# A change to a kernel

A Trainium2 kernel in raw Bass. Each change is traced through the code before it is run; then its result is given, and at the end why.

## The inputs

From the reference program:

~~~python
kernel_name = 'mk_cond_resid_d4_seqx_r4_c012d0'
~~~

The reference program's inputs, by name, type and shape:

~~~text
x: float32 [64, 64, 512]
itok_B_0_15: int32 [64]
itok_B_0_6: int32 [64]
itok_Bx257_0_4111: int32 [64, 257]
itok_B_37_3939: int32 [64]
itok_B_0_7: int32 [64]
fside_8xS_0: float32 [8, 64]
L0_cond_W: float32 [16, 512, 512]
L0_cond_b: float32 [16, 512]
L1_cond_W: float32 [512, 512]
L1_cond_A: float32 [8, 16, 512]
L1_cond_Bm: float32 [8, 512, 16]
L1_cond_scalings: float32 [8]
L2_cond_Wq: float32 [512, 512]
L2_cond_Wk: float32 [256, 512]
L2_cond_Wv: float32 [256, 512]
L2_cond_Wo: float32 [512, 512]
L2_cond_q_norm_scale: float32 [64]
L2_cond_k_norm_scale: float32 [64]
L2_cond_k_blocks: float32 [4112, 4, 16, 64]
L2_cond_v_blocks: float32 [4112, 4, 16, 64]
L3_cond_weights: float32 [8, 64, 64]
~~~

## The kernel

This version passes the check below. Parts that the changes do not touch are left out, as marked.

~~~python
import concourse.bass as bass
from concourse import mybir
from contextlib import ExitStack
F32 = mybir.dt.float32
F32R = mybir.dt.float32r
I32 = mybir.dt.int32
ALU = mybir.AluOpType
ACT = mybir.ActivationFunctionType
AX = mybir.AxisListType
NB, T, D = 64, 64, 512
P = 128
DC = D // P
NP = NB // 2
NE, NA, RANK, NS = 16, 8, 16, 8
H, G, HD = 8, 4, 64
GP = G // 2
BLK, NSLOT, NBLK = 16, 257, 4112
WIN = 256
NK = WIN + T
KVD = 2 * G * HD
WSLOT = (WIN + T) // BLK + 1
NWIN = 254
RUNS = T // BLK + 1
NRUN = NB * RUNS
PREP_STEP = NP - 8
EPS = 1e-6
NONE = 60000
BIG = float(2.0 ** 100)
NEGLEN = WIN + WSLOT * BLK
BITS = 9
ROWLEN = NK + 2 ** BITS
def build(nc, a):
    ctx = ExitStack()
    with ctx:
        def sb(name, shape, dt=F32, scope=ctx):
            return scope.enter_context(nc.sbuf_tensor(name, shape, dt))
        def sem(name):
            return ctx.enter_context(nc.semaphore(name))
        new_rows = nc.dram_tensor("new_rows", (NB * T, KVD), F32).ap()
        x2_dram = nc.dram_tensor("x2_dram", (NP, P, D), F32).ap()
        q_dram = nc.dram_tensor("q_dram", (NB, P, GP * P), F32).ap()
        writer = nc.dram_tensor("writer", (NBLK, BLK), I32).ap()
        tok_dram = nc.dram_tensor("tok_dram", (NB, RUNS * BLK), F32).ap()
        blk_dram = nc.dram_tensor("blk_dram", (NB, RUNS), F32).ap()
        ident = sb("ident", [P, P])
        band = sb("band", [P, NK])
        neg_iota = sb("neg_iota", [P, NK])
        gains = sb("gains", [P, 2, 4, 32])
        gain_in = sb("gain_in", [P, 2, HD])
        ids_sb = sb("ids_sb", [1, 3, NB], I32)
        lora_mask = sb("lora_mask", [P, NB])
        neg_half = sb("neg_half", [P, 12])
        thr = sb("thr", [P, NB])
        idx = sb("idx", [P, NB, 5], I32)
        scol = sb("scol", [P, 24])
        icol = sb("icol", [P, 16], I32)
        kvl_row = sb("kvl_row", [P, NB], I32)
        ad_row = sb("ad_row", [P, NB], I32)
        fcols = sb("fcols", [P, 12])
        mrow = sb("mrow", [P, RUNS * BLK])
        run_row = sb("run_row", [P, NRUN])
        win_i = sb("win_i", [P, 2, WSLOT], I32)
        win_f = sb("win_f", [P, 2, WSLOT])
        tok1 = sb("tok1", [P, RUNS * BLK])
        tmp1 = sb("tmp1", [P, RUNS * BLK])
        blk_row = sb("blk_row", [P, NRUN])
        same = sb("same", [P, 3, NRUN])
        later = sb("later", [P, NRUN])
        merged = sb("merged", [P, 3, BLK])
        merged2 = sb("merged2", [P, 3, BLK])
        merged_i = sb("merged_i", [P, 3, BLK], I32)
        run_col = sb("run_col", [P, 3])
        cnt = sb("cnt", [P, 3])
        wr_idx = sb("wr_idx", [P, 3], I32)
        table_i = sb("table_i", [P, WSLOT, BLK], I32)
        rows = [sb(f"rows{i}", [P, ROWLEN]) for i in range(2)]
        shifted = sb("shifted", [P, ROWLEN])
        bits = sb("bits", [P, BITS])
        none_i = sb("none_i", [P, NBLK * BLK // P], I32)
        ring = sb("ring", [P, 4, DC * D])
        xt = sb("xt", [P, 2, DC, P])
        x_in = sb("x_in", [P, 2, D])
        bias_in = sb("bias_in", [P, 2, D])
        cs = sb("cs", [P, 2, P])
        xb = x_in
        x1 = sb("x1", [P, 2, D])
        xam = sb("xam", [P, 2, P])
        x2 = sb("x2", [P, 2, D])
        sq = sb("sq", [P, 12, HD])
        ss = sb("ss", [P, 2, 12])
        rms = sb("rms", [P, 2, 12])
        tab = sb("tab", [P, 2, 2, 4, 32])
        rot_a = sb("rot_a", [P, 12, HD])
        rot_b = sb("rot_b", [P, 12, HD])
        rot = sb("rot", [P, 12, HD])
        q_rot = sb("q_rot", [P, 2, D])
        kv_out = sb("kv_out", [P, 2, KVD])
        q_t = sb("q_t", [P, 2, 2, DC, T])
        stage = sb("stage", [P, DC * (2 * D + KVD)])
        w1_stage = stage[:, 0:DC * D].rearrange("p (c n) -> p c n", c=DC)
        wqkv_stage = stage[:, DC * D:].rearrange("p (c n) -> p c n", c=DC)
        wo_stage = w1_stage
        tok_row = stage[:, 0:NRUN * BLK].rearrange("p (r o) -> p r o", o=BLK)
        with ExitStack() as first:
            w1_hi, w1_lo = (sb(n, [P, DC, D], F32R, first) for n in ("w1_hi", "w1_lo"))
            wqkv_hi, wqkv_lo = (sb(n, [P, DC, D + KVD], F32R, first) for n in ("wqkv_hi", "wqkv_lo"))
            lora_a = sb("lora_a", [P, DC, P], F32, first)
            lora_b = sb("lora_b", [P, D], F32, first)
            x1t = sb("x1t", [P, DC, P], F32, first)
            x1t_hi, x1t_lo, x2t_hi, x2t_lo = (sb(n, [P, DC, P], F32R, first) for n in ("x1t_hi", "x1t_lo", "x2t_hi", "x2t_lo"))
        q_in = sb("q_in", [P, 4, GP, P])
        wo_hi, wo_lo = (sb(n, [P, DC, D], F32R) for n in ("wo_hi", "wo_lo"))
        kt = sb("kt", [P, 2, GP, NK])
        big = sb("big", [P, 2 * 2 * G * NK])
        sm = big[:, 0:2 * G * NK].rearrange("p (s g n) -> p s g n", s=2, g=G)
        prob = big[:, 2 * G * NK:].rearrange("p (s g n) -> p s g n", s=2, g=G)
        mask = sb("mask", [P, 2, NK])
        neg_max = sb("neg_max", [P, 2, G])
        row_sum = sb("row_sum", [P, 2, G])
        recip = sb("recip", [P, 2, G])
        pt = sb("pt", [P, 2, 2, 2, P])
        pt2 = sb("pt2", [T, 2, 2, P])
        ot_hi, ot_lo = (sb(n, [P, 2, DC, P], F32R) for n in ("ot_hi", "ot_lo"))
        x2_in, x3, x4 = x_in, bias_in, x1
        bd = sb("bd", [P, 2, P])
        sbias = sb("sbias", [P, 2, 1])
        idx_now = sb("idx_now", [P, 4, 5], I32)
        kv = ring[:, :, 0:3 * KVD].rearrange("p s (c n) -> p s c n", c=3)
        ps = [ctx.enter_context(nc.psum_tensor(f"ps{i}", [P, 512], F32)) for i in range(8)]
        ps_l0, ps_t2, ps_t3, ps_t1, ps_q, ps_kv, ps_la, ps_l1 = ps
        ps_s, ps_kt, ps_pt, ps_pt2, ps_o, ps_x = ps[0:2], ps[2], ps[3:5], ps[5], ps[6], ps[7]
        ld_ids, ld_small, ld_w1, ld_wqkv, ld_late, ld_wo = (sem(n) for n in (
            "ld_ids", "ld_small", "ld_w1", "ld_wqkv", "ld_late", "ld_wo"))
        cols_i, win_idx_ready, win_loaded = sem("cols_i"), sem("win_idx_ready"), sem("win_loaded")
        dv = sem("dv")
# ... lines 136 to 156 left out
        idx_copied = sem("idx_copied")
        g_old = [sem(f"g_old{i}") for i in range(4)]
        g_new = [sem(f"g_new{i}") for i in range(4)]
        s_done, kt_done, pt_done, pv_done = sem("s_done"), sem("kt_done"), sem("pt_done"), sem("pv_done")
# ... lines 161 to 166 left out
        SMALL_DMAS = 10
        IN_DMAS = 6
        PAIR_DMAS = 5
        def loop(eng, step, slots, first, end, last):
            for n in range(first):
                step(n, n // slots, n % slots)
            with eng.Fori(first // slots, last // slots) as j:
                for s in range(slots):
                    step(j * slots + s, j, s)
            for n in range(last, end):
                step(n, n // slots, n % slots)
        def on(n, lag, count):
            return not isinstance(n, int) or 0 <= n - lag < count
        def wait(eng, semaphore, value):
            if not isinstance(value, int) or value > 0:
                eng.wait_ge(semaphore, value)
        waits_passed = {"pool": sem("pool_waits_passed"), "dve": sem("dve_waits_passed")}
        def wait_alone(eng, name, semaphore, value):
            wait(eng, semaphore, value)
            if not isinstance(value, int):
                eng.sem_inc(waits_passed[name], 1)
        block = ctx.enter_context(nc.Block())
        @block.sync
        def _(sp):
# ... lines 191 to 202 left out
            def load_in(k, j, s):
                wait(sp, l0_done, k - 1)
                wait(sp, x1_ready, k - 1)
                wait(sp, tab_ready, k - 1)
                sp.dma_start(xt[:, s, :, :], a["xt"][bass.ds(k, 1)].rearrange("o p c t -> (o p) c t")).then_inc(ld_in[s], 16)
                sp.dma_start(x_in[:, s, :], a["x"][bass.ds(k, 1)].rearrange("o p d -> (o p) d")).then_inc(ld_in[s], 16)
                for h in range(2):
                    e = sp.value_load(ids_sb[0:1, 0, bass.ds(k * 2 + h, 1)], min_val=0, max_val=NE - 1)
                    sp.dma_start(ring[:, 2 * s + h, :], a["w0"][bass.ds(e, 1)].rearrange("o p n -> (o p) n")).then_inc(
                        ld_w0[2 * s + h], 16)
                    sp.dma_start(bias_in[T * h:T * h + T, s, :], a["b0"][bass.ds(e, 1)].rearrange(
                        "o d -> (o d)").partition_broadcast(T)).then_inc(ld_in[s], 16)
                    p0 = sp.value_load(ids_sb[0:1, 2, bass.ds(k * 2 + h, 1)], min_val=0, max_val=NSLOT * BLK - T)
                    sp.dma_start(cs[T * h:T * h + T, s, :], a["rope"][bass.ds(p0, T), :]).then_inc(ld_in[s], 16)
            load_in(0, 0, 0)
            sp.dma_start(ident[:, :], a["ident"]).then_inc(ld_w1, 16)
# ... lines 219 to 225 left out
            def phase_one(k, j, s):
                if on(k, 0, NP):
                    load_in(k, j, s)
                if on(k, 3, NP):
                    t = (s + 1) % 2
                    sp.wait_ge(x2_ready, k - 2)
                    sp.dma_start(x2_dram[bass.ds(k - 3, 1)].rearrange("o p d -> (o p) d"), x2[:, t, :]).then_inc(st_x2[t], 16)
                if on(k, 4, NP):
                    sp.wait_ge(rot_ready, k - 3)
                    sp.wait_ge(sqv_ready, k - 3)
                    sp.dma_start(new_rows[bass.ds((k - 4) * P, P), :], kv_out[:, s, :]).then_inc(st_kv[s], 16)
            for k in range(2, 4):
                phase_one(k, k // 2, k % 2)
# ... lines 239 to 262 left out
            def load_queries(b, s):
                wait(sp, s_done, b * G - 3 * G if not isinstance(b, int) or b >= 4 else 0)
                sp.dma_start(q_in[:, s, :, :].rearrange("p g m -> p (g m)"),
                             q_dram[bass.ds(b, 1)].rearrange("o p n -> (o p) n")).then_inc(ld_q[s], 16)
            for b in range(2):
                load_queries(b, b)
            def phase_two(b, j, s):
                if on(b, -2, NB):
                    load_queries(b + 2, (s + 2) % 4)
                if s % 2 == 0 and on(b, 6, NB):
                    k, t = (b // 2 if isinstance(b, int) else j * 2 + s // 2) - 3, 1 - s // 2
                    sp.wait_ge(x4_ready, k + 1)
                    sp.dma_start(a["out"][bass.ds(k, 1)].rearrange("o p d -> (o p) d"), x4[:, t, :]).then_inc(st_out[t], 16)
                if s % 2 == 0 and on(b, 2, NB):
                    k, t = (b // 2 if isinstance(b, int) else j * 2 + s // 2) - 1, 1 - s // 2
                    wait(sp, x4_ready, k - 1)
                    sp.dma_start(x2_in[:, t, :], x2_dram[bass.ds(k, 1)].rearrange("o p d -> (o p) d")).then_inc(ld_pair[t], 16)
                    for h in range(2):
                        u = sp.value_load(ids_sb[0:1, 1, bass.ds(k * 2 + h, 1)], min_val=0, max_val=NS - 1)
                        sp.dma_start(bd[T * h:T * h + T, t, T * h:T * h + T],
                                     a["w3"][bass.ds(u, 1)].rearrange("o c d -> (o c) d")).then_inc(ld_pair[t], 16)
                        sp.dma_start(sbias[T * h:T * h + T, t, :],
                                     a["b3"][bass.ds(u, 1)].rearrange("o d n -> (o d) n")).then_inc(ld_pair[t], 16)
            loop(sp, phase_two, 4, 8, NB + 6, NB - 4)
            for t in range(2):
                sp.wait_ge(st_out[t], NP // 2 * 16)
                sp.wait_ge(st_kv[t], NP // 2 * 16)
            sp.wait_ge(writer_stored, 48)
            sp.wait_ge(none_stored, 16)
        @block.gpsimd
        def _(pool):
            nc.gpsimd.memset(none_i[:, :], NONE).then_inc(pool_set, 1)
            nc.gpsimd.memset(neg_half[:, :], -0.5).then_inc(pool_set, 1)
            pool.wait_ge(win_idx_ready, 1)
            for w in range(2):
                pool.indirect_dma_start(out=win_i[:, w, :], out_offset=None, in_=a["windows"],
                                        in_offset=bass.IndirectOffsetOnAxis(ap=icol[:, 4 + w:5 + w], axis=0)).then_inc(win_loaded, 16)
            def store_writers():
                pool.wait_ge(none_stored, 16)
                pool.wait_ge(merged_ready, 1)
                for m in range(3):
                    n = P if m < 2 else NB
                    pool.indirect_dma_start(out=writer, out_offset=bass.IndirectOffsetOnAxis(ap=wr_idx[0:n, m:m + 1], axis=0),
                                            in_=merged_i[0:n, m, :], in_offset=None,
                                            bounds_check=NBLK - 1, oob_is_err=False).then_inc(writer_stored, 16)
            def load_writers(w0, w1):
                pool.wait_ge(writer_stored, 48)
                for w in range(w0, w1):
                    pool.indirect_dma_start(out=table_i[:, w, :], out_offset=None, in_=writer,
                                            in_offset=bass.IndirectOffsetOnAxis(ap=win_i[:, 0, w:w + 1], axis=0)).then_inc(
                                                table_loaded, 16)
            def sum_x_bias(k, j, s):
                pool.wait_ge(ld_in[s], IN_DMAS * 16 * (j + 1))
                nc.gpsimd.tensor_tensor(xb[:, s, :], x_in[:, s, :], bias_in[:, s, :], ALU.add).then_inc(xb_ready, 1)
            def split_wqkv():
                pool.wait_ge(w_hi_ready, 2)
                nc.gpsimd.tensor_tensor(wqkv_lo[:, :, :], wqkv_stage, wqkv_hi[:, :, :].bitcast(F32), ALU.subtract).then_inc(wqkv_lo_ready, 1)
            SIDE = {0: split_wqkv, PREP_STEP + 3: store_writers}
            for n in range(3):
                SIDE[PREP_STEP + 4 + n] = lambda n=n: load_writers(7 * n, 7 * n + 7)
            def phase_one(k, j, s):
                if on(k, 2, NP):
                    pool.wait_ge(ss_ready, k - 1)
                    nc.gpsimd.tensor_tensor(rms[:, s, :], ss[:, s, :], neg_half[:, :], ALU.pow).then_inc(rms_ready, 1)
                    pool.wait_ge(ab_ready, k - 1)
                    wait(pool, rot_ready, k - 2)
                    nc.gpsimd.tensor_tensor(rot[:, :, :], rot_a[:, :, :], rot_b[:, :, :], ALU.add).then_inc(rot_sum, 1)
                    pool.wait_ge(rot_sum, k - 1)
                    pool.wait_ge(rms_ready, k - 1)
                    wait(pool, t3_done, k - 3)
                    wait(pool, st_kv[s], 16 * (j - 1))
                    nc.gpsimd.tensor_tensor(q_rot[:, s, :].rearrange("p (g d) -> p g d", d=HD), rot[:, 0:8, :],
                                            rms[:, s, 0:8].unsqueeze(2).to_broadcast([P, 8, HD]), ALU.mult)
                    nc.gpsimd.tensor_tensor(kv_out[:, s, 0:256].rearrange("p (g d) -> p g d", d=HD), rot[:, 8:12, :],
                                            rms[:, s, 8:12].unsqueeze(2).to_broadcast([P, 4, HD]), ALU.mult).then_inc(rot_ready, 1)
                if on(k, -1, NP):
                    sum_x_bias(k + 1, j + s, 1 - s)
                if on(k, 0, NP):
                    wait(pool, ab_ready, k - 1)
                    nc.gpsimd.tensor_tensor(tab[:, s, :, :, :].rearrange("p w f n -> p w (f n)"),
                                            gains[:, :, :, :].rearrange("p w f n -> p w (f n)"),
                                            cs[:, s, :].unsqueeze(1).to_broadcast([P, 2, P]), ALU.mult).then_inc(tab_ready, 1)
                if isinstance(k, int) and k in SIDE:
                    SIDE[k]()
            sum_x_bias(0, 0, 0)
            pool.wait_ge(gains_ready, 1)
            loop(pool, phase_one, 2, 4, NP + 2, PREP_STEP)
            pool.wait_ge(idx_ready, 1)
            pool.wait_ge(l0_done, NP)
            pool.wait_ge(h_done, NP)
            pool.wait_ge(qkv_done, NP)
            nc.gpsimd.memset(bd[:, :, :], 0.0).then_inc(pool_set, 1)
            def gather_old(b, j, s):
                wait_alone(pool, "pool", pv_done, 2 * b - 6 if not isinstance(b, int) or b >= 4 else 0)
                nc.gpsimd.tensor_copy(idx_now[:, s, :], idx[:, bass.ds(b, 1), :].rearrange("p o n -> p (o n)")).then_inc(idx_copied, 1)
                wait_alone(pool, "pool", idx_copied, b + 1)
                for c in range(2):
                    pool.indirect_dma_start(out=kv[:, s, c, :], out_offset=None, in_=a["kvrows"],
                                            in_offset=bass.IndirectOffsetOnAxis(ap=idx_now[:, s, c:c + 1], axis=0)).then_inc(g_old[s], 16)
            def gather_new(b, j, s):
                pool.indirect_dma_start(out=kv[0:T, s, 2, :], out_offset=None, in_=new_rows,
                                        in_offset=bass.IndirectOffsetOnAxis(ap=idx_now[0:T, s, 4:5], axis=0)).then_inc(g_new[s], 16)
                wait_alone(pool, "pool", g_old[s], 32 * (j + 1))
                for c in range(2):
                    pool.indirect_dma_start(out=kv[:, s, c, :], out_offset=None, in_=new_rows,
                                            in_offset=bass.IndirectOffsetOnAxis(ap=idx_now[:, s, 2 + c:3 + c], axis=0),
                                            bounds_check=NB * T - 1, oob_is_err=False).then_inc(g_new[s], 16)
            gather_old(0, 0, 0)
            gather_old(1, 0, 1)
            for s in range(2):
                pool.wait_ge(st_kv[s], NP // 2 * 16)
            gather_new(0, 0, 0)
            gather_new(1, 0, 1)
            def phase_two(b, j, s):
                gather_old(b, j, s)
                gather_new(b, j, s)
            for b in range(2, 4):
                phase_two(b, 0, b)
            with pool.Fori(1, NB // 4) as j:
                for s in range(4):
                    phase_two(j * 4 + s, j, s)
        @block.tensor
        def _(pe):
            def phase_one(k, j, s):
                r = 1 - s
                if on(k, 0, NP):
                    pe.wait_ge(ld_in[s], IN_DMAS * 16 * (j + 1))
                    pe.wait_ge(ld_w0[2 * s], 16 * (j + 1))
                    pe.wait_ge(ld_w0[2 * s + 1], 16 * (j + 1))
                    wait(pe, x1_ready, k)
                    for c in range(DC):
                        for h in range(2):
                            last = nc.tensor.matmul(ps_l0[T * h:T * h + T, :], xt[:, s, c, T * h:T * h + T],
                                                    ring[:, 2 * s + h, c * D:(c + 1) * D], start=(c == 0), stop=(c == DC - 1))
                    last.then_inc(l0_done, 1)
                if on(k, 1, NP):
                    pe.wait_ge(x2_ready, k)
                    wait(pe, x2lo_ready, k - 1)
                    for c in range(DC):
                        last = nc.tensor.transpose(ps_t2[:, c * P:(c + 1) * P], x2[:, r, c * P:(c + 1) * P], ident[:, :])
                    last.then_inc(t2_done, 1)
                if isinstance(k, int) and k == NP:
                    pe.wait_ge(rows_ready, 1)
                    pe.wait_ge(x1hi_ready, NP)
                    for c in range(3):
                        n = P if c < 2 else T
                        last = nc.tensor.transpose(ps_t1[0:n, c * P:(c + 1) * P], rows[1][:, c * P:c * P + n], ident[:, :])
                    last.then_inc(idx_t, 1)
                if on(k, 2, NP):
                    pe.wait_ge(rot_ready, k - 1)
                    wait(pe, qt_ready, k - 2)
                    for c in range(DC):
                        last = nc.tensor.transpose(ps_t3[:, c * P:(c + 1) * P], q_rot[:, s, c * P:(c + 1) * P], ident[:, :])
                    last.then_inc(t3_done, 1)
                if on(k, 0, NP):
                    pe.wait_ge(x1_ready, k + 1)
                    wait(pe, x1hi_ready, k)
                    if isinstance(k, int) and k == 0:
                        pe.wait_ge(ld_w1, 4 * 16)
                    for c in range(DC):
                        last = nc.tensor.transpose(ps_t1[:, c * P:(c + 1) * P], x1[:, s, c * P:(c + 1) * P], ident[:, :])
                    last.then_inc(t1_done, 1)
                if on(k, 1, NP):
                    pe.wait_ge(x2hi_ready, k)
                    wait(pe, ab_ready, k - 1)
                    wait(pe, sqv_ready, k - 1)
                    if isinstance(k, int) and k == 1:
                        pe.wait_ge(w_hi_ready, 2)
                    for ps_out, n0 in ((ps_q, 0), (ps_kv, D)):
                        for c in range(DC):
                            nc.tensor.matmul(ps_out[:, :], x2t_hi[:, c, :], wqkv_hi[:, c, n0:n0 + D], start=(c == 0), stop=False)
                    pe.wait_ge(x2lo_ready, k)
                    if isinstance(k, int) and k == 1:
                        pe.wait_ge(wqkv_lo_ready, 1)
                    for ps_out, n0 in ((ps_q, 0), (ps_kv, D)):
                        for c in range(DC):
                            nc.tensor.matmul(ps_out[:, :], x2t_lo[:, c, :], wqkv_hi[:, c, n0:n0 + D], start=False, stop=False)
                        for c in range(DC):
                            last = nc.tensor.matmul(ps_out[:, :], x2t_hi[:, c, :], wqkv_lo[:, c, n0:n0 + D], start=False, stop=(c == DC - 1))
                    last.then_inc(qkv_done, 1)
                if on(k, 0, NP):
                    pe.wait_ge(x1t_ready, k + 1)
                    wait(pe, xam_ready, k)
                    for c in range(DC):
                        last = nc.tensor.matmul(ps_la[:, 0:P], lora_a[:, c, :], x1t[:, c, :], start=(c == 0), stop=(c == DC - 1))
                    last.then_inc(la_done, 1)
                    wait(pe, x2_ready, k)
                    if isinstance(k, int) and k == 0:
                        pe.wait_ge(w_hi_ready, 1)
                        pe.wait_ge(w1_lo_ready, 1)
                    pe.wait_ge(x1hi_ready, k + 1)
                    pe.wait_ge(x1lo_ready, k + 1)
                    for x_part, w_part in ((x1t_hi, w1_hi), (x1t_hi, w1_lo), (x1t_lo, w1_hi)):
                        for c in range(DC):
                            nc.tensor.matmul(ps_l1[:, :], x_part[:, c, :], w_part[:, c, :],
                                             start=(c == 0 and x_part is x1t_hi and w_part is w1_hi), stop=False)
                    pe.wait_ge(xam_ready, k + 1)
                    nc.tensor.matmul(ps_l1[:, :], xam[:, s, :], lora_b[:, :], start=False, stop=True).then_inc(h_done, 1)
            loop(pe, phase_one, 2, 4, NP + 2, NP)
            pe.wait_ge(idx_ready, 1)
            pe.wait_ge(x2_ready, NP)
            pe.wait_ge(ab_ready, NP)
# ... lines 465 to 467 left out
            def transpose_keys(b, j, s, p):
                if p == 0:
                    pe.wait_ge(g_old[s], 32 * (j + 1))
                    pe.wait_ge(g_new[s], 48 * (j + 1))
                wait(pe, kt_ready, 2 * b + p)
                for c in range(3):
                    n = P if c < 2 else T
                    last = nc.tensor.transpose(ps_kt[:, c * P:c * P + n], kv[0:n, s, c, p * P:(p + 1) * P], ident[0:n, 0:n])
                last.then_inc(kt_done, 1)
            for p in range(GP):
                transpose_keys(0, 0, 0, p)
            def phase_two(b, j, s):
                r = (s - 1) % 4
                first_half, second_half = s % 2 == 1 and on(b, 3, NB), s % 2 == 0 and on(b, 4, NB)
                pair = (b // 2 if isinstance(b, int) else j * 2 + s // 2) - (1 if s % 2 else 2)
                pair_s = (s // 2 + s % 2) % 2
                def scores(g):
                    wait(pe, sm_ready, G * b + g - 1)
                    if g % 2 == 0:
                        pe.wait_ge(kt_ready, 2 * b + g // 2 + 1)
                    if g == 0:
                        pe.wait_ge(ld_q[s], 16 * (j + 1))
                    r0 = HD * (g % 2)
                    nc.tensor.matmul(ps_s[g % 2][:, 0:NK], q_in[r0:r0 + HD, s, g // 2, :], kt[r0:r0 + HD, s % 2, g // 2, :],
                                     start=True, stop=True).then_inc(s_done, 1)
                def transpose_probs(p):
                    pe.wait_ge(prob_ready, G * b - G + 2 * p + 2)
                    wait(pe, pt_ready, 2 * b - 3 + p)
                    wait(pe, pt2_ready, 2 * b - 2 + p)
                    for q in range(2):
                        for c in range(3):
                            n = P if c < 2 else T
                            dst = ps_pt[p][:, (q * 2 + c) * P:(q * 2 + c + 1) * P] if c < 2 else \
                                ps_pt2[0:T, (p * 2 + q) * P:(p * 2 + q + 1) * P]
                            last = nc.tensor.transpose(dst, prob[:, r % 2, 2 * p + q, c * P:c * P + n], ident[:, :])
                    last.then_inc(pt_done, 1)
# ... lines 504 to 516 left out
                def project(chunks):
                    for c in chunks:
                        for n, (o_part, w_part) in enumerate(((ot_hi, wo_hi), (ot_hi, wo_lo), (ot_lo, wo_hi))):
                            last = nc.tensor.matmul(ps_x[:, :], o_part[:, pair_s, c, :], w_part[:, c, :],
                                                    start=(c == 0 and n == 0), stop=(c == DC - 1 and n == 2))
                    return last
# ... lines 523 to 549 left out
                if second_half:
                    pe.wait_ge(x3_ready, pair + 1)
                    pe.wait_ge(ld_pair[pair_s], PAIR_DMAS * 16 * j)
                    nc.tensor.matmul(ps_x[:, :], bd[:, pair_s, :], x3[:, pair_s, :], start=True, stop=True).then_inc(l3_done, 1)
            loop(pe, phase_two, 4, 4, NB + 3, NB - 4)
        @block.scalar
        def _(act):
            act.wait_ge(ld_w1, 4 * 16)
            nc.scalar.activation(w1_hi[:, :, :], w1_stage, ACT.Copy).then_inc(w_hi_ready, 1)
            def phase_one(k, j, s):
                r = 1 - s
                if on(k, 1, NP):
                    act.wait_ge(t2_done, k)
                    wait(act, qkv_done, k - 1)
                    nc.scalar.activation(x2t_hi[:, :, :].rearrange("p c t -> p (c t)"), ps_t2[:, :], ACT.Copy).then_inc(x2hi_ready, 1)
                if on(k, 2, NP):
                    act.wait_ge(t3_done, k - 1)
                    wait(act, st_q[s], 16 * j - 16)
                    nc.scalar.activation(q_t[:, s, :, :, :], ps_t3[:, :].rearrange("p (c h t) -> p h c t", c=DC, h=2),
                                         ACT.Copy).then_inc(qt_ready, 1)
                if on(k, 0, NP):
                    act.wait_ge(t1_done, k + 1)
                    wait(act, h_done, k)
                    nc.scalar.activation(x1t_hi[:, :, :].rearrange("p c t -> p (c t)"), ps_t1[:, :], ACT.Copy).then_inc(x1hi_ready, 1)
                    nc.scalar.activation(x1t[:, :, :].rearrange("p c t -> p (c t)"), ps_t1[:, :], ACT.Copy).then_inc(x1t_ready, 1)
                if isinstance(k, int) and k == 0:
                    act.wait_ge(ld_wqkv, 3 * 16)
                    nc.scalar.activation(wqkv_hi[:, :, :], wqkv_stage, ACT.Copy).then_inc(w_hi_ready, 1)
                if on(k, 2, NP):
                    act.wait_ge(qt_ready, k - 1)
                    act.dma_start(q_dram[bass.ds(k * 2 - 4, 2)].rearrange("h p n -> p h n"),
                                  q_t[:, s, :, :, :].rearrange("p h c t -> p h (c t)")).then_inc(st_q[s], 16)
                if on(k, 1, NP):
                    act.wait_ge(qkv_done, k)
                    wait(act, ss_ready, k - 1)
                    nc.scalar.activation(sq[:, 0:8, :].rearrange("p g d -> p (g d)"), ps_q[:, :], ACT.Square)
                    nc.scalar.activation(sq[:, 8:12, :].rearrange("p g d -> p (g d)"), ps_kv[:, 0:256], ACT.Square)
                    wait(act, st_kv[r], 16 * (j - 1 + s))
                    nc.scalar.activation(kv_out[:, r, 256:512], ps_kv[:, 256:512], ACT.Copy).then_inc(sqv_ready, 1)
            loop(act, phase_one, 2, 4, NP + 2, NP)
            def copy_keys(b, s, p):
                act.wait_ge(kt_done, 2 * b + p + 1)
                wait(act, s_done, G * b - G if not isinstance(b, int) or b >= 2 else 0)
                nc.scalar.activation(kt[:, s % 2, p, :], ps_kt[:, 0:NK], ACT.Copy).then_inc(kt_ready, 1)
# ... lines 594 to 597 left out
            for p in range(GP):
                copy_keys(0, 0, p)
            def phase_two(b, j, s):
                def exps(g):
                    act.wait_ge(sm_ready, G * b + g + 1)
                    wait(act, pt_done, 2 * b - 2)
                    nc.scalar.activation(prob[:, s % 2, g, :], sm[:, s % 2, g, :], ACT.Exp, bias=neg_max[:, s % 2, g:g + 1],
                                         scale=-1.0, accum_out=row_sum[:, s % 2, g:g + 1]).then_inc(e_ready, 1)
                def copy_own(p):
                    act.wait_ge(pt_done, 2 * b - 1 + p)
                    wait(act, pv_done, 2 * b - 3 + p)
                    nc.scalar.activation(pt2[:, p, :, :].rearrange("p q t -> p (q t)"),
                                         ps_pt2[0:T, p * 2 * P:(p + 1) * 2 * P], ACT.Copy).then_inc(pt2_ready, 1)
                if on(b, 0, NB):
                    exps(0)
                    exps(1)
                if on(b, 1, NB):
                    copy_own(0)
                if on(b, 0, NB):
                    exps(2)
                if on(b, 1, NB):
                    copy_own(1)
                if on(b, 0, NB):
                    exps(3)
                if on(b, -1, NB):
                    copy_keys(b + 1, s + 1, 0)
                    copy_keys(b + 1, s + 1, 1)
                if on(b, 1, NB):
                    pair = (b - 1) // 2 if isinstance(b, int) else j * 2 + (s - 1) // 2
                    h = (s - 1) % 2
                    act.wait_ge(pv_done, 2 * b)
                    wait(act, wo_done, pair - 1)
                    nc.scalar.activation(ot_hi[:, ((s - 1) % 4) // 2, :, T * h:T * h + T],
                                         ps_o[:, 0:2 * P].rearrange("p (c t) -> p c t", c=2 * GP), ACT.Copy).then_inc(othi_ready, 1)
            loop(act, phase_two, 4, 4, NB + 1, NB - 4)
        @block.vector
        def _(dve):
            chain = [0]
            def link(ins):
                chain[0] += 1
                ins.then_inc(dv, 1)
                dve.wait_ge(dv, chain[0])
            V = nc.vector
            BCOL, ACOL, BROW, R0 = 0, 1, 2, 3
            dve.wait_ge(ld_small, SMALL_DMAS * 16)
            link(V.tensor_scalar(icol[:, 1:2], icol[:, 0:1], BLK - 1, None, ALU.bitwise_and))
            link(V.tensor_scalar(icol[:, 2:3], icol[:, 0:1], float(WIN), 0.0, ALU.subtract, ALU.max))
            link(V.tensor_scalar(icol[:, 3:4], icol[:, 2:3], 4, None, ALU.logical_shift_right))
            link(V.tensor_scalar(icol[:, 6:7], icol[:, 0:1], 4, None, ALU.logical_shift_right))
            link(V.tensor_tensor(icol[:, 4:5], icol[:, 3:4], fcols[:, BROW:BROW + 1], ALU.add))
            V.tensor_tensor(icol[:, 5:6], icol[:, 6:7], fcols[:, BROW:BROW + 1], ALU.add).then_inc(win_idx_ready, 1)
            link(V.tensor_scalar(scol[:, 1:2], icol[:, 0:1], float(WIN), None, ALU.is_ge))
            link(V.tensor_tensor(scol[:, 2:3], scol[:, 1:2], icol[:, 1:2], ALU.mult))
            link(V.scalar_tensor_tensor(icol[:, 7:8], icol[:, 0:1], float(WIN), scol[:, 2:3], ALU.min, ALU.add))
            for n in range(BITS):
                link(V.tensor_scalar(icol[:, 8:9], icol[:, 7:8], n, 1, ALU.logical_shift_right, ALU.bitwise_and))
                link(V.tensor_copy(bits[:, n:n + 1], icol[:, 8:9]))
            link(V.tensor_copy(scol[:, 3:4], icol[:, 1:2]))
            link(V.tensor_scalar(tmp1[:, :], mrow[:, :], scol[:, 3:4], None, ALU.subtract))
            link(V.tensor_scalar(tok1[:, :], tmp1[:, :], fcols[:, BCOL:BCOL + 1], None, ALU.add))
            link(V.scalar_tensor_tensor(tok1[:, :], tmp1[:, :], 0.0, tok1[:, :], ALU.is_ge, ALU.mult))
            link(V.scalar_tensor_tensor(tok1[:, :], tmp1[:, :], float(T - 1), tok1[:, :], ALU.is_le, ALU.mult))
            link(V.tensor_scalar(lora_mask[:, :], ad_row[:, :], fcols[:, ACOL:ACOL + 1], scol[:, 0:1], ALU.is_equal, ALU.mult))
            link(V.tensor_scalar(thr[:, :], kvl_row[:, :], -BIG, BIG * WIN, ALU.mult, ALU.add))
            link(V.tensor_scalar(gain_in[:, :, :], gain_in[:, :, :], 1.0, None, ALU.add))
            for w, g in ((0, -1.0 / 16.0), (1, 1.0)):
                for f, half, sign in ((0, 0, 1.0), (1, 1, 1.0), (2, 1, -1.0), (3, 0, 1.0)):
                    link(V.tensor_scalar(gains[:, w, f, :], gain_in[:, w, 32 * half:32 * half + 32], g * sign, None, ALU.mult))
            V.tensor_copy(scol[:, 4:5], scol[:, 3:4]).then_inc(gains_ready, 1)
            dve.wait_ge(w_hi_ready, 1)
            V.tensor_tensor(w1_lo[:, :, :], w1_stage, w1_hi[:, :, :].bitcast(F32), ALU.subtract).then_inc(w1_lo_ready, 1)
            def take_tables():
                dve.wait_ge(win_loaded, 32)
                link(V.tensor_copy(win_f[:, :, :], win_i[:, :, :]))
                V.tensor_copy(scol[:, 5:6], scol[:, 3:4]).then_inc(cols_i, 1)
                for m in range(3):
                    for h in range(2 if m < 2 else 1):
                        link(V.tensor_copy(run_col[T * h:T * h + T, m:m + 1], win_f[T * h:T * h + T, 1, 2 * m + h:2 * m + h + 1]))
            def merge_runs(m):
                dve.wait_ge(runs_loaded, 32)
                n = P if m < 2 else NB
                link(V.tensor_scalar(same[0:n, m, :], blk_row[0:n, :], run_col[0:n, m:m + 1], None, ALU.is_equal))
                link(V.scalar_tensor_tensor(later[0:n, :], run_row[0:n, :], fcols[0:n, R0 + m:R0 + m + 1], same[0:n, m, :],
                                            ALU.is_gt, ALU.mult, accum_out=cnt[0:n, m:m + 1]))
                for o in range(BLK):
                    link(V.tensor_tensor_reduce(later[0:n, :], same[0:n, m, :], tok_row[0:n, :, o], 1.0, 0.0, ALU.mult, ALU.max,
                                                accum_out=merged[0:n, m, o:o + 1]))
                link(V.scalar_tensor_tensor(wr_idx[0:n, m:m + 1], cnt[0:n, m:m + 1], 8192.0, run_col[0:n, m:m + 1], ALU.mult, ALU.add))
                link(V.tensor_scalar(merged2[0:n, m, :], merged[0:n, m, :], 0.0, NONE + 1.0, ALU.is_equal, ALU.mult))
                link(V.scalar_tensor_tensor(merged_i[0:n, m, :], merged[0:n, m, :], -1.0, merged2[0:n, m, :], ALU.add, ALU.add))
                if m == 2:
                    V.tensor_copy(scol[:, 6:7], scol[:, 3:4]).then_inc(merged_ready, 1)
            def make_rows():
                link(V.memset(rows[0][:, NEGLEN:], 0.0))
                link(V.tensor_scalar(win_f[:, 0, :], win_f[:, 0, :], float(BLK), None, ALU.mult))
                link(V.tensor_tensor(rows[0][0:NB, WIN:NEGLEN].rearrange("p (w o) -> p w o", o=BLK),
                                     win_f[0:NB, 0, :].unsqueeze(2).to_broadcast([NB, WSLOT, BLK]),
                                     mrow[0:NB, 0:BLK].unsqueeze(1).to_broadcast([NB, WSLOT, BLK]), ALU.add))
                dve.wait_ge(table_loaded, 16 * WSLOT)
                link(V.tensor_copy(rows[0][NB:P, WIN:NEGLEN], table_i[NB:P, :, :].rearrange("p w o -> p (w o)")))
                link(V.tensor_copy(rows[0][:, 0:WIN], rows[0][:, WIN:WIN + 1].to_broadcast([P, WIN])))
                for i, n in enumerate(reversed(range(BITS))):
                    size = NK + 2 ** n - 1
                    src, dst = rows[i % 2], rows[(i + 1) % 2]
                    link(V.tensor_tensor(shifted[:, 0:size], src[:, 2 ** n:2 ** n + size], src[:, 0:size], ALU.subtract))
                    link(V.scalar_tensor_tensor(dst[:, 0:size], shifted[:, 0:size], bits[:, n:n + 1], src[:, 0:size], ALU.mult, ALU.add))
                V.tensor_copy(scol[:, 7:8], scol[:, 3:4]).then_inc(rows_ready, 1)
            def take_indices():
                dve.wait_ge(idx_t, 1)
                tview = ps_t1[:, :].rearrange("p (c w b) -> p c w b", c=4, w=2)
                for c, w, col in ((0, 0, 0), (1, 0, 1), (0, 1, 2), (1, 1, 3)):
                    V.tensor_copy(idx[:, :, col], tview[:, c, w, :])
                V.memset(idx[T:P, :, 4], 0)
                V.tensor_copy(idx[0:T, :, 4], tview[0:T, 2, 1, :]).then_inc(idx_ready, 1)
            SIDE = {2: take_tables, NP - 1: make_rows, NP: take_indices}
            for m in range(3):
                SIDE[PREP_STEP + m] = lambda m=m: merge_runs(m)
            def phase_one(k, j, s):
                r = 1 - s
                if on(k, 0, NP):
                    dve.wait_ge(l0_done, k + 1)
                    dve.wait_ge(xb_ready, k + 1)
                    wait(dve, t1_done, k - 1)
                    wait(dve, x2_ready, k - 1)
                    V.tensor_tensor(x1[:, s, :], ps_l0[:, :], xb[:, s, :], ALU.add).then_inc(x1_ready, 1)
                if on(k, 1, NP):
                    dve.wait_ge(x2hi_ready, k)
                    V.tensor_tensor(x2t_lo[:, :, :].rearrange("p c t -> p (c t)"), ps_t2[:, :],
                                    x2t_hi[:, :, :].rearrange("p c t -> p (c t)").bitcast(F32), ALU.subtract).then_inc(x2lo_ready, 1)
                if on(k, 0, NP):
                    dve.wait_ge(x1t_ready, k + 1)
                    V.tensor_tensor(x1t_lo[:, :, :], x1t[:, :, :], x1t_hi[:, :, :].bitcast(F32), ALU.subtract).then_inc(x1lo_ready, 1)
                if isinstance(k, int) and k in SIDE:
                    SIDE[k]()
                if on(k, 0, NP):
                    dve.wait_ge(la_done, k + 1)
                    wait(dve, h_done, k - 1)
                    V.tensor_tensor(xam[:, s, :].rearrange("p (h t) -> p h t", h=2), ps_la[:, 0:P].rearrange("p (h t) -> p h t", h=2),
                                    lora_mask[:, bass.ds(k * 2, 2)].unsqueeze(2).to_broadcast([P, 2, T]), ALU.mult).then_inc(xam_ready, 1)
                if on(k, 1, NP):
                    dve.wait_ge(sqv_ready, k)
                    wait(dve, rms_ready, k - 2)
                    V.tensor_reduce(ss[:, r, :], sq[:, :, :], AX.X, ALU.add).then_inc(rms_a, 1)
                    dve.wait_ge(rms_a, k)
                    V.tensor_scalar(ss[:, r, :], ss[:, r, :], 1.0 / HD, EPS, ALU.mult, ALU.add).then_inc(ss_ready, 1)
                    dve.wait_ge(tab_ready, k)
                    wait(dve, rot_sum, k - 1)
                    for w, src, g0, n in ((0, ps_q, 0, 8), (1, ps_kv, 8, 4)):
                        u = src[:, 0:n * HD].rearrange("p (g d) -> p g d", d=HD)
                        t = tab[:, r, w, :, :]
                        V.tensor_tensor(rot_a[:, g0:g0 + n, :], u, t[:, 0:2, :].rearrange("p f n -> p (f n)").unsqueeze(1).to_broadcast(
                            [P, n, HD]), ALU.mult)
                        V.tensor_tensor(rot_b[:, g0:g0 + n, 0:32], u[:, :, 32:64], t[:, 2, :].unsqueeze(1).to_broadcast([P, n, 32]), ALU.mult)
                        last = V.tensor_tensor(rot_b[:, g0:g0 + n, 32:64], u[:, :, 0:32], t[:, 3, :].unsqueeze(1).to_broadcast([P, n, 32]),
                                               ALU.mult)
                    last.then_inc(ab_ready, 1)
                if on(k, 0, NP):
                    dve.wait_ge(h_done, k + 1)
                    wait(dve, t2_done, k - 1)
                    wait(dve, st_x2[s], 16 * j)
                    V.tensor_tensor(x2[:, s, :], ps_l1[:, :], x1[:, s, :], ALU.add).then_inc(x2_ready, 1)
            loop(dve, phase_one, 2, 4, NP + 2, PREP_STEP)
            def make_mask(b, s):
                wait(dve, sm_ready, G * b - G)
                V.scalar_tensor_tensor(mask[:, s % 2, :], neg_iota[:, :], thr[:, bass.ds(b, 1)], band[:, :],
                                       ALU.add, ALU.max).then_inc(mask_ready, 1)
            dve.wait_ge(ld_late, 2 * 16)
            make_mask(0, 0)
            dve.wait_ge(wo_hi_ready, 1)
            V.tensor_tensor(wo_lo[:, :, :], wo_stage, wo_hi[:, :, :].bitcast(F32), ALU.subtract).then_inc(wo_lo_ready, 1)
            def phase_two(b, j, s):
                def copy_probs(p):
                    dve.wait_ge(pt_done, 2 * b - 1 + p)
                    wait(dve, pv_done, 2 * b - 3 + p)
                    V.tensor_copy(pt[:, p, :, :, :].rearrange("p q c t -> p (q c t)"), ps_pt[p][:, :]).then_inc(pt_ready, 1)
                def split_outputs():
                    dve.wait_ge(othi_ready, b)
                    h, t = (s - 1) % 2, ((s - 1) % 4) // 2
                    V.tensor_tensor(ot_lo[:, t, :, T * h:T * h + T], ps_o[:, 0:2 * P].rearrange("p (c t) -> p c t", c=2 * GP),
                                    ot_hi[:, t, :, T * h:T * h + T].bitcast(F32), ALU.subtract).then_inc(ot_ready, 1)
                turn = s % 2 == 0 and on(b, 4, NB)
                pair, pair_s = (b // 2 if isinstance(b, int) else j * 2 + s // 2) - 2, s // 2
                def masked(g):
                    dve.wait_ge(s_done, G * b + g + 1)
                    wait_alone(dve, "dve", e_ready, G * b + g - 2 * G + 1)
                    V.tensor_tensor_reduce(sm[:, s % 2, g, :], ps_s[g % 2][:, 0:NK], mask[:, s % 2, :], 1.0, 3.0e38,
                                           ALU.add, ALU.min, accum_out=neg_max[:, s % 2, g:g + 1]).then_inc(sm_ready, 1)
                if on(b, 0, NB):
                    dve.wait_ge(mask_ready, b + 1)
                    masked(0)
                    masked(1)
                if on(b, 1, NB):
                    copy_probs(0)
                if on(b, 0, NB):
                    masked(2)
                    masked(3)
                if on(b, 1, NB):
                    copy_probs(1)
                if on(b, 0, NB):
                    dve.wait_ge(e_ready, G * b + G)
                    wait(dve, prob_ready, G * b - G)
                    V.reciprocal(recip[:, s % 2, :], row_sum[:, s % 2, :]).then_inc(recip_ready, 1)
                    dve.wait_ge(recip_ready, b + 1)
                    for g in range(G):
                        V.tensor_scalar(prob[:, s % 2, g, :], prob[:, s % 2, g, :], recip[:, s % 2, g:g + 1], None,
                                        ALU.mult).then_inc(prob_ready, 1)
                if turn:
                    dve.wait_ge(wo_done, pair + 1)
                    dve.wait_ge(ld_pair[pair_s], PAIR_DMAS * 16 * j)
                    V.tensor_tensor(x3[:, pair_s, :], ps_x[:, :], x2_in[:, pair_s, :], ALU.add).then_inc(x3_ready, 1)
                if on(b, -1, NB):
                    make_mask(b + 1, s + 1)
                if on(b, 1, NB):
                    split_outputs()
                if turn:
                    dve.wait_ge(l3_done, pair + 1)
                    dve.wait_ge(x3_ready, pair + 1)
                    wait(dve, st_out[pair_s], 16 * (j - 1))
                    V.scalar_tensor_tensor(x4[:, pair_s, :], ps_x[:, :], sbias[:, pair_s, 0:1], x3[:, pair_s, :],
                                           ALU.add, ALU.add).then_inc(x4_ready, 1)
            loop(dve, phase_two, 4, 8, NB + 3, NB - 4)
def kernel(x, itok_B_0_15, itok_B_0_6, itok_Bx257_0_4111, itok_B_37_3939, itok_B_0_7, fside_8xS_0, L0_cond_W, L0_cond_b,
           L1_cond_W, L1_cond_A, L1_cond_Bm, L1_cond_scalings, L2_cond_Wq, L2_cond_Wk, L2_cond_Wv, L2_cond_Wo,
# ... lines 821 to 824 left out
    A = np.ascontiguousarray
    x = np.asarray(x)
    ids = np.stack([np.asarray(itok_B_0_15), np.asarray(itok_B_0_7), np.asarray(itok_B_37_3939)])[None]
    table = np.asarray(itok_Bx257_0_4111)
    padded = np.concatenate([table, np.repeat(table[:, -1:], NWIN + WSLOT - 1 - NSLOT, axis=1)], axis=1)
    windows = np.lib.stride_tricks.sliding_window_view(padded, WSLOT, axis=1)
    wq = np.asarray(L2_cond_Wq).reshape(GP, 2, 2, HD, DC, P).transpose(5, 4, 0, 2, 1, 3)
    wo = np.asarray(L2_cond_Wo).reshape(D, GP, 2, 2, HD).transpose(2, 4, 1, 3, 0)
    kvrows = np.concatenate([np.asarray(t).transpose(0, 2, 1, 3).reshape(NBLK * BLK, G * HD)
                             for t in (L2_cond_k_blocks, L2_cond_v_blocks)], axis=1)
    arrays = {
        "x": A(x.reshape(NP, P, D)),
# ... lines 837 to 866 left out
    inv = np.float32(1.0) / np.float32(10000.0) ** (np.arange(HD // 2, dtype=np.float32) / np.float32(HD // 2))
    angle = np.arange(NSLOT * BLK, dtype=np.float32)[:, None] * inv.astype(np.float32)
    cos, sin = np.cos(angle).astype(np.float32), np.sin(angle).astype(np.float32)
    arrays.update({
        "fcols": fcols,
        "mrow": A(np.broadcast_to(np.arange(RUNS * BLK, dtype=np.float32), (P, RUNS * BLK))),
        "runrow": A(np.broadcast_to(np.arange(NRUN, dtype=np.float32), (P, NRUN))),
        "ident": np.eye(P, dtype=np.float32),
        "band": np.where((i > t) & (i <= WIN + t), 0.0, BIG).astype(np.float32),
        "negiota": A(np.broadcast_to(-BIG * i, (P, NK)).astype(np.float32)),
        "rope": A(np.concatenate([cos, cos, sin, sin], axis=1)),
    })
    nc = bacc.Bacc("TRN2", target_bir_lowering=False, num_devices=1)
    aps = {n: nc.dram_tensor("in_" + n, v.shape, mybir.dt.from_np(v.dtype), kind="ExternalInput").ap() for n, v in arrays.items()}
    aps["out"] = nc.dram_tensor("out", (NP, P, D), F32, kind="ExternalOutput").ap()
# ... lines 882 to 885 left out
~~~

## The check

Each version is built for the chip and then run in the instruction-level simulator with its race detector on. The run must end, and the outputs must be finite and agree with the reference within bounds. A version can fail by a data race, a semaphore race, a deadlock, NaN or inf, wrong values, a read of memory that it has not written, or a refusal by the build. The simulator fills memory that was never written with NaN and refuses most reads of bytes that still belong to an earlier tile.

## Change 1, to the kernel above

~~~diff
--- before.py
+++ after.py
@@ -25,6 +25,7 @@
 PREP_STEP = NP - 8
 EPS = 1e-6
 NONE = 60000
+SKIP = float(2 ** 20)
 BIG = float(2.0 ** 100)
 NEGLEN = WIN + WSLOT * BLK
 BITS = 9
@@ -52,6 +53,7 @@
         neg_half = sb("neg_half", [P, 12])
         thr = sb("thr", [P, NB])
         idx = sb("idx", [P, NB, 5], I32)
+        cached = sb("cached", [P, 2, NB])
         scol = sb("scol", [P, 24])
         icol = sb("icol", [P, 16], I32)
         kvl_row = sb("kvl_row", [P, NB], I32)
@@ -358,11 +360,11 @@
                 wait_alone(pool, "pool", idx_copied, b + 1)
                 for c in range(2):
                     pool.indirect_dma_start(out=kv[:, s, c, :], out_offset=None, in_=a["kvrows"],
-                                            in_offset=bass.IndirectOffsetOnAxis(ap=idx_now[:, s, c:c + 1], axis=0)).then_inc(g_old[s], 16)
+                                            in_offset=bass.IndirectOffsetOnAxis(ap=idx_now[:, s, c:c + 1], axis=0),
+                                            bounds_check=NBLK * BLK - 1, oob_is_err=False).then_inc(g_old[s], 16)
             def gather_new(b, j, s):
                 pool.indirect_dma_start(out=kv[0:T, s, 2, :], out_offset=None, in_=new_rows,
                                         in_offset=bass.IndirectOffsetOnAxis(ap=idx_now[0:T, s, 4:5], axis=0)).then_inc(g_new[s], 16)
-                wait_alone(pool, "pool", g_old[s], 32 * (j + 1))
                 for c in range(2):
                     pool.indirect_dma_start(out=kv[:, s, c, :], out_offset=None, in_=new_rows,
                                             in_offset=bass.IndirectOffsetOnAxis(ap=idx_now[:, s, 2 + c:3 + c], axis=0),
@@ -705,8 +707,10 @@
             def take_indices():
                 dve.wait_ge(idx_t, 1)
                 tview = ps_t1[:, :].rearrange("p (c w b) -> p c w b", c=4, w=2)
-                for c, w, col in ((0, 0, 0), (1, 0, 1), (0, 1, 2), (1, 1, 3)):
-                    V.tensor_copy(idx[:, :, col], tview[:, c, w, :])
+                for c in range(2):
+                    link(V.tensor_scalar(cached[:, c, :], tview[:, c, 1, :], float(NONE), SKIP, ALU.is_lt, ALU.mult))
+                    V.tensor_tensor(idx[:, :, c], tview[:, c, 0, :], cached[:, c, :], ALU.add)
+                    V.tensor_copy(idx[:, :, 2 + c], tview[:, c, 1, :])
                 V.memset(idx[T:P, :, 4], 0)
                 V.tensor_copy(idx[0:T, :, 4], tview[0:T, 2, 1, :]).then_inc(idx_ready, 1)
             SIDE = {2: take_tables, NP - 1: make_rows, NP: take_indices}
~~~

### Trace

1. The hunks, in order:
   - `SKIP = float(2 ** 20)` is a new constant.
   - `cached`, [P, 2, NB] fp32, is a new SBUF tensor of 512 bytes per partition.
   - `gather_old` gets `bounds_check=NBLK * BLK - 1, oob_is_err=False`, with the same destination `kv[:, s, c, :]` and the same `g_old[s]`.
   - `gather_new` loses `wait_alone(pool, "pool", g_old[s], 32 * (j + 1))`.
   - `take_indices` computes `cached` from `ps_t1`, adds it into `idx[:, :, c]`, and copies `idx[:, :, 2 + c]` as before.

2. Space: growth is 512 bytes per partition. The total is not formed here.

3. `take_indices` operands. The `tensor_scalar` reads one PSUM view and writes fp32 SBUF. The `tensor_tensor` reads PSUM `tview[:, c, 0, :]` and SBUF `cached`, so only one input is in PSUM, which the Trainium skill's PSUM page requires. All start at partition 0. These are legal on the Vector engine.

4. Is `cached` read before it lands? `link` increments `dv` and waits for the new count before the `tensor_tensor`. Columns c=0 and c=1 are distinct, so the second trip overwrites nothing still being read. `SIDE[NP]` runs only for the Python integer k=32, so the `chain` count is not inside a hardware loop. `idx_ready` stays on the last copy; the four writes to `idx` before it are Vector instructions on its strict FIFO queue.

5. Does anything rewrite `ps_t1` meanwhile? PE waits `x1hi_ready` NP before its index transposes, and the k=NP and k=NP+1 steps have no `on(k, 0, NP)` work, so no later x1 transpose touches the bank. That closes it.

6. Values. `merged_i` is merged-1+merged2: no writer gives -1+60001 = 60000; a writer gives a token row. `is_lt` 60000 then yields 1·2^20 for a token row, 0 for none. A cached table row of at most 65791 becomes at most 1114367, exact below 2^24 in fp32. The bound is 4112·16-1 = 65791: every shifted index is skipped and every unshifted one is fetched.

7. The other gather: its bound is 64·64-1 = 4095, so 60000 is skipped and a token row is fetched. For each partition and c, exactly one of the two gathers writes. Partition p of `idx[:, b, c]` and `idx[:, b, 2+c]` come from the same transposed position of the row half and the writer half, so the pairing holds. No row is left holding stale ring bytes.

8. The removed wait: old and new gathers into `kv[:, s, c, :]` can now overlap. The Trainium skill's DMA page says two DMAs on one queue are unordered, so queue order cannot help. Do they touch the same bytes? By step 7 the written partitions are disjoint. A detector that counted the full access pattern of a skipping gather would still see write against write. The printed passing code issues three `store_writers` scatters to `writer` with no wait between them, relying on distinct or skipped rows; that accords with tracking of rows really written, though there the indirect side is the destination. The point remains a risk without a deciding line.

9. Who else depended on the wait? Slot reuse: `gather_old(b)` at b=4 waits `pv_done` 2, the end of batch 0. PE transposed that batch only after `g_old[0]` reached 32 and `g_new[0]` 48, so all five DMAs had landed. At b=7, slot 3, the wait is 8, batches 0 to 3. At b=63 it is 120, batches through 59, again the slot's previous user. `idx_now[:, s, :]` is rewritten after the same wait.

10. Semaphores: PE waits `g_old[s]` at 32(j+1), the full sum of both DMAs of trip j; `g_new[s]` is 48(j+1), the sum of three. The next trip's increments come only after `pv_done`, so neither wait can be met by a mix. `waits_passed["pool"]` gets fewer increments, and no printed line waits on it.

11. `new_rows` readiness: batches 0 and 1 wait `st_kv[0]` and `st_kv[1]` at 256 before any new gather, and later ones follow in Pool program order. This does not depend on the removed wait.

12. Forecast: indices, completion counts and slot reuse hold. The riskiest access is the unordered pair of gathers into `kv[:, s, c, :]`, closed by the `cached` shift against 65791 and 60000 against 4095, which make the written rows disjoint. A race report from coarse tracking of the destination is the main way to fail; a pass is somewhat more likely.

Verdict before the run: it passes the check (chance of passing: 58 in 100).

### Result

The version failed with a data race.

~~~text
RaceCondition: Single-core race (core 0)
WRITE(ring) without proper synchronization with prior op WRITE(ring) that updates g_old0 to 16, but this WRITE only waited on g_old0 >= 0. Both are SDMA packets (numbered per (queue, engine) ring, over the whole run, in the order their producers registered them): prior is packets on SWDGE queue 0 (qPoolDynamic) engines 0,1,2,3,4,5,6,7,8,9,10,11,12,13,14,15 (#26 on engine 0); current is packets on SWDGE queue 0 (qPoolDynamic) engines 0,1,2,3,4,5,6,7,8,9,10,11,12,13,14,15 (#31 on engine 0): same ring (engine 0), but no packet from #26 up to (not including) #31 carries DMB or WB, and a bit on the [cut]
Prior Instruction I-1434 :  PL DMACopy out=[dt.float32@ring_set:[[8192, 128], [1, 512]]] in=[dt.float32@in_kvrows_set:[[512, 65792], [1, 512]], dt.int32@idx_now_set:[[20, 128], [1, 1]], R[Pool_val_65791_1432]] queue=qPoolDynamic mode=Copy oob_is_err=False cce_op=AluOpType.bypass single_packet=False ant_dge_precooked=False  update:S[g_old0]+=16
Current Instruction I-1453 :  PL DMACopy out=[dt.float32@ring_set:[[8192, 128], [1, 512]]] in=[dt.float32@new_rows_set:[[512, 4096], [1, 512]], dt.int32@idx_now_set+2:[[20, 128], [1, 1]], R[Pool_val_4095_1451]] queue=qPoolDynamic mode=Copy oob_is_err=False cce_op=AluOpType.bypass single_packet=False ant_dge_precooked=False  update:S[g_new0]+=16
~~~

## Why change 1 failed

Another version passed the same check. Against the failing version (the hunks that bear on the fault; 2 others are left out):

~~~diff
--- before.py
+++ after.py
@@ -360,29 +358,28 @@
                 wait_alone(pool, "pool", idx_copied, b + 1)
                 for c in range(2):
                     pool.indirect_dma_start(out=kv[:, s, c, :], out_offset=None, in_=a["kvrows"],
-                                            in_offset=bass.IndirectOffsetOnAxis(ap=idx_now[:, s, c:c + 1], axis=0),
-                                            bounds_check=NBLK * BLK - 1, oob_is_err=False).then_inc(g_old[s], 16)
+                                            in_offset=bass.IndirectOffsetOnAxis(ap=idx_now[:, s, c:c + 1], axis=0)).then_inc(g_old[s], 16)
             def gather_new(b, j, s):
                 pool.indirect_dma_start(out=kv[0:T, s, 2, :], out_offset=None, in_=new_rows,
                                         in_offset=bass.IndirectOffsetOnAxis(ap=idx_now[0:T, s, 4:5], axis=0)).then_inc(g_new[s], 16)
+                wait_alone(pool, "pool", g_old[s], 32 * (j + 1))
                 for c in range(2):
                     pool.indirect_dma_start(out=kv[:, s, c, :], out_offset=None, in_=new_rows,
                                             in_offset=bass.IndirectOffsetOnAxis(ap=idx_now[:, s, 2 + c:3 + c], axis=0),
                                             bounds_check=NB * T - 1, oob_is_err=False).then_inc(g_new[s], 16)
-            gather_old(0, 0, 0)
-            gather_old(1, 0, 1)
+            for b in range(4):
+                gather_old(b, 0, b)
             for s in range(2):
                 pool.wait_ge(st_kv[s], NP // 2 * 16)
-            gather_new(0, 0, 0)
-            gather_new(1, 0, 1)
+            for b in range(3):
+                gather_new(b, 0, b)
             def phase_two(b, j, s):
                 gather_old(b, j, s)
-                gather_new(b, j, s)
-            for b in range(2, 4):
-                phase_two(b, 0, b)
+                gather_new(b - 1, j - (s == 0), (s - 1) % 4)
             with pool.Fori(1, NB // 4) as j:
                 for s in range(4):
                     phase_two(j * 4 + s, j, s)
+            gather_new(NB - 1, NB // 4 - 1, 3)
         @block.tensor
         def _(pe):
             def phase_one(k, j, s):
@@ -707,10 +704,8 @@
             def take_indices():
                 dve.wait_ge(idx_t, 1)
                 tview = ps_t1[:, :].rearrange("p (c w b) -> p c w b", c=4, w=2)
-                for c in range(2):
-                    link(V.tensor_scalar(cached[:, c, :], tview[:, c, 1, :], float(NONE), SKIP, ALU.is_lt, ALU.mult))
-                    V.tensor_tensor(idx[:, :, c], tview[:, c, 0, :], cached[:, c, :], ALU.add)
-                    V.tensor_copy(idx[:, :, 2 + c], tview[:, c, 1, :])
+                for c, w, col in ((0, 0, 0), (1, 0, 1), (0, 1, 2), (1, 1, 3)):
+                    V.tensor_copy(idx[:, :, col], tview[:, c, w, :])
                 V.memset(idx[T:P, :, 4], 0)
                 V.tensor_copy(idx[0:T, :, 4], tview[0:T, 2, 1, :]).then_inc(idx_ready, 1)
             SIDE = {2: take_tables, NP - 1: make_rows, NP: take_indices}
~~~

`gather_old(0, 0, 0)` issues the `kvrows` gather into `kv[:, 0, 0, :]`, which raises `g_old0` to 16 (I-1434). `gather_new(0, 0, 0)` then issues the `new_rows` gather into the same `kv[:, 0, 0, :]` (I-1453). The change deleted `wait_alone(pool, "pool", g_old[s], 32 * (j + 1))`, so the second waited only on `g_old0 >= 0`.

The deciding rule comes from the message. Both instructions carry the whole destination `[[8192, 128], [1, 512]]`, and the message says that the shared ring does not order them, since no packet between carries DMB or WB. It does not speak of skipped rows; that these still count as written is inferred, because by step 7 the rows really written were disjoint and the pair was reported all the same. The DMA page agrees that one queue does not order a later DMA's write after an earlier DMA's write.

The repair's restored `wait_alone`, in the gather hunk, removes the race. It is a true cure there: old gathers fetch every row again, so the new rows must land second. Running `gather_new` one batch behind keeps that wait late.

On a chip the failing version likely takes no harm: token rows give an old index of at least 2^20, above 65791, and 60000 exceeds 4095, so each row has one writer. That rests on an out-of-bounds index writing nothing, as the passing new gather already assumes; no skill page states it and it is not run.

The trace in hindsight. Step 8 reached the exact pair and the exact risk: "A detector that counted the full access pattern of a skipping gather would still see write against write." It then weighed `store_writers` as evidence for tracking by rows, although it noted that the indirect side there is the destination. In the gathers the destination `kv[:, s, c, :]` is a direct pattern of 128 partitions and only the source is indexed, so the printed destination names all its bytes. Nothing between the two writes orders them once the `wait_alone` is gone.

Step 12 called that pair "closed" by index values. Disjointness by data is an argument about results, not an ordering that a checker of accesses must accept. Its remark about coarse tracking was right and should have carried the forecast.

The recounts hold: 65791, 1114367, 4095, and `pv_done` at 2, 8 and 120. Step 4 miscounts without effect: five writes to `idx`, the `memset` included, come before the last copy, not four. Step 5 closes too early: `ps_t1` is `ps[3]`, which is also `ps_pt[0]`, and what guards it from the later probability transposes is `pe.wait_ge(idx_ready, 1)` after the PE's first loop.

To carry over. When a change removes the semaphore wait between two gathers into one direct destination, expect the race detector to compare the full destination patterns, even if bounds checks make the rows actually written disjoint.
